# A change to a kernel

A Trainium2 kernel in raw Bass. Each change is traced through the code before it is run; then its result is given, and at the end why.

## The inputs

From the reference program:

~~~python
kernel_name = 'mk_flamingo_gated_d4_seqx_r4_c39a11'
~~~

The reference program's inputs, by name, type and shape:

~~~text
x: float32 [2, 1024, 256]
ctx_1024: float32 [2, 77, 256]
g_xattn: float32 [4]
g_ffn: float32 [4]
L0_ffn_w_gate: float32 [704, 256]
L0_ffn_w_up: float32 [704, 256]
L0_ffn_w_down: float32 [256, 704]
L1_xattn_Wq: float32 [256, 256]
L1_xattn_bq: float32 [256]
L1_xattn_Wk: float32 [256, 256]
L1_xattn_bk: float32 [256]
L1_xattn_Wv: float32 [256, 256]
L1_xattn_bv: float32 [256]
L1_xattn_We: float32 [256, 256]
L1_xattn_be: float32 [256]
L1_ffn_W1: float32 [256, 1024]
L1_ffn_b1: float32 [1024]
L1_ffn_W2: float32 [1024, 256]
L1_ffn_b2: float32 [256]
L2_xattn_ln_gamma: float32 [256]
L2_xattn_ln_beta: float32 [256]
L2_xattn_w_q: float32 [256, 1024]
L2_xattn_w_kv: float32 [256, 2048]
L2_xattn_w_out: float32 [1024, 256]
L2_xattn_b_out: float32 [256]
L2_xattn_gate: float32 [1]
L2_ffn_kernel: float32 [256, 256]
L2_ffn_bias: float32 [256]
L2_ffn_a: float32 [256, 16]
L2_ffn_b: float32 [16, 256]
L3_xattn_Wq: float32 [256, 256]
L3_xattn_bq: float32 [256]
L3_xattn_Wk: float32 [256, 256]
L3_xattn_bk: float32 [256]
L3_xattn_Wv: float32 [256, 256]
L3_xattn_bv: float32 [256]
L3_xattn_Wo: float32 [256, 256]
L3_xattn_bo: float32 [256]
L3_ffn_gate_w: float32 [16, 256]
L3_ffn_w_gate: float32 [16, 256, 128]
L3_ffn_w_up: float32 [16, 256, 128]
L3_ffn_w_down: float32 [16, 128, 256]
L3_ffn_sw_gate: float32 [256, 128]
L3_ffn_sw_up: float32 [256, 128]
L3_ffn_sw_down: float32 [128, 256]
~~~

## The kernel

This version passes the check below. Parts that the changes do not touch are left out, as marked.

~~~python
from contextlib import ExitStack
import concourse.bass as bass
from concourse import mybir
from concourse.alu_op_type import AluOpType as ALU
F32 = mybir.dt.float32
F32R = mybir.dt.float32r
BF16 = mybir.dt.bfloat16
I32 = mybir.dt.int32
ACT = mybir.ActivationFunctionType
AX_X = mybir.AxisListType.X
AX_XY = mybir.AxisListType.XY
RMAX = bass.bass_isa.ReduceOp.max
P = 128
D = 256
KD = D // P
B, S = 2, 1024
T = B * S // P
TB = T // B
SK = 77
H = 16
HK = H * SK
KT = -(-HK // P)
# ... lines 23 to 42 left out
class Count:
    def __init__(self, sem=None):
        self.sem, self.base, self.k, self.odd = sem, 0, 0, 0
# ... lines 46 to 48 left out
    def up(self):
        self.k += 1
        self.odd ^= 1
        return self.n
# ... lines 53 to 64 left out
def wait(eng, sem, value):
    if not (isinstance(value, int) and value <= 0):
        eng.wait_ge(sem, value)
def pipeline(eng, first, step, counts=(), last=T, ahead=2):
    if not counts:
        for s in range(first, last + 1):
            step(s, s % 2)
        return
    trips = (T - 4 - ahead) // 2
    for s in range(first, 4):
        step(s, s % 2)
    def pair(i):
        step(2 * i + 4, 0)
        step(2 * i + 5, 1)
    looped(eng, counts, trips, pair)
    for s in range(4 + 2 * trips, last + 1):
        step(s, s % 2)
def flamingo(nc, x_in, ctx_t, ctx_r, gates, tables, attn_in, bias_rows, fp4_in, ffn1_in, ffn2_in, moe_in,
             v_pairs, out):
    with ExitStack() as stack:
# ... lines 85 to 114 left out
        early, early_at = region("early", 13376)
# ... lines 116 to 118 left out
        def carve(arena, at, shape, dt=F32, rows=P):
# ... lines 120 to 137 left out
        at = [0]
        A[2] = carve(zone2, at, (KD, B * HK))
        Wo[2] = carve(zone2, at, (8, D))
        VO = carve(zone2, at, (B * KT, D))
# ... lines 142 to 148 left out
        for l, at in ((3, [2 * B * HK]), (1, [ZONE13_TEMPS])):
# ... lines 150 to 152 left out
        at = [2 * B * HK]
        wguT = carve(early, at, (KD, 2 * FI))
        wdT = carve(early, at, (FP // P, D))
        FP4_END = at[0]
# ... lines 157 to 175 left out
        bank = [psum[:, 512 * n:512 * n + 512] for n in range(8)]
        def banks_of(first, n, cols):
            return psum[:, 512 * first:512 * (first + n)].rearrange("p (a b) -> p a b", a=n)[:, :, 0:cols]
        ld = {n: sem(f"ld_{n}") for n in ("x0", "x1", "x2", "x3", "ctx", "gate", "masks", "small", "wk2", "wq2", "wv2",
                                          "wo", "bias", "fp4_gate", "fp4_up", "fp4_down", "late", "ffn2",
                                          "shares", *(f"share{n}" for n in range(RING)), "vout", "vin3", "vin1", "out")}
# ... lines 182 to 197 left out
        chain_n = Count(chain)
        pool_chain = sem("pool_chain")
        def link(dve, instruction):
            instruction.then_inc(chain, 1)
            dve.wait_ge(chain, chain_n.up())
        def settle(eng, taken=vector_waits_taken):
            eng.sem_inc(taken, 1)
        def stage_sems(name, *names):
            return {n: sem(f"{name}_{n}") for n in names}
        FRONT = ("stat_ready", "rstd_ready", "xn_ready", "tr_filled", "tr_copied")
        set_s = stage_sems("setup", "filled", "read", "prep", "wq_scaled", "kb_hi_done", "kb_lo_done", "vp_zero",
# ... lines 209 to 231 left out
        def ln_root(pool, t, slot, s):
            wait(pool, s["stat_ready"], t + 1)
            pool.tensor_tensor(rstd[:, slot:slot + 1], ve[:, slot:slot + 1], mhalf[:, 0:1],
                               ALU.pow).then_inc(s["rstd_ready"], 1)
        def ln_apply(dve, t, slot, s, dst):
            wait(dve, s["rstd_ready"], t + 1)
            return dve.tensor_scalar(dst, xt(t), mv[:, slot, 0:1], rstd[:, slot:slot + 1], ALU.subtract,
                                     ALU.mult)
        def ln_apply_one(dve, t, slot, s, dst):
            wait(dve, s["rstd_ready"], t + 1)
# ... lines 242 to 255 left out
        def transposes(pe, s, tr, blocks, banks):
            wait(pe, s["tr_copied"], tr.n - 1)
# ... lines 258 to 263 left out
            last.then_inc(s["tr_filled"], 1)
            tr.up()
        def take(act, s, tr, dst, rows, cols, banks, shape=None):
# ... lines 267 to 269 left out
            act.wait_ge(s["tr_filled"], tr.up())
            act.copy(dst, src).then_inc(s["tr_copied"], 1)
        at = [0]
# ... lines 273 to 284 left out
        at = [common]
        sg = carve(work, at, (2, FI // 2))
        QW = D + FI
        yq = [carve(work, at, (QW,)) for _ in range(2)]
        mq = carve(work, at, (QW,))
        xhq = [carve(work, at, (D + FP,)) for _ in range(2)]
        hqT = carve(work, at, (FP // P, P))
        qsc = [carve(work, at, (64,)) for _ in range(2)]
# ... lines 293 to 295 left out
        at = [2 * D]
# ... lines 297 to 299 left out
        rf = [carve(work, at, (512,)) for _ in range(2)]
        r_hi = [rounded(f"r_hi{k}", work_at, at[0] + 512 * k, [P, 512]) for k in range(2)]
        r_lo = [rounded(f"r_lo{k}", work_at, at[0] + 512 * (2 + k), [P, 512]) for k in range(2)]
        at = [2 * D]
        esg = [carve(work, at, (512,)) for _ in range(2)]
        hf = [carve(work, at, (512,)) for _ in range(2)]
# ... lines 306 to 308 left out
        share = [carve(work, at, (512,)) for _ in range(RING)]
# ... lines 310 to 318 left out
        def setup_layout():
            got = {l: {} for l in (1, 2, 3)}
            def put(l, names, slab, at):
                for name in names:
                    n = H * WIDTH[l] // P
                    shape, rows = {"WqT": ((n, D), P), "Wq": ((KD, 1024), P), "Wk": ((KD, n * P), P),
                                   "Wv": ((KD, n * P), P), "KB": ((B, H * SK), P),
                                   "beta": ((KD,), P), "gsc": ((KD,), P), "qvec": ((KD,), P), "qcol": ((n,), P),
                                   "bv": ((n * P,), SK), "v": ((B, n * P), SK),
                                   "vp": ((B * KT, WIDTH[l]), P)}[name]
                    got[l][name] = carve(slab, at, shape, F32, rows)
            put(2, ("Wq", "Wk"), early, [FP4_END])
            at = [0]
            put(2, ("KB", "WqT", "Wv"), zone13, at)
            put(1, ("vp",), zone13, at)
            put(1, ("WqT", "Wk", "Wv", "v"), zone2, [0])
            at = [zone2_used]
            put(3, ("vp",), zone2, at)
            put(2, ("beta", "gsc", "qvec", "qcol"), zone2, at)
            put(3, ("WqT", "Wk", "bv"), work, [ffn0_end])
            put(3, ("Wv", "v"), late, [0])
            for l in (1, 3):
                got[l]["KB"] = kb_raw[l].rearrange("p (b x) -> p b x", b=B)
                got[l]["qb"] = qb[l][:]
                got[l]["bk"] = bk[l][:]
# ... lines 344 to 351 stand in the diff
        prT0 = carve(work, at, (P,), F32, SK)
        raw_gu = carve(work, at, (11, D))
        aux = [at[0] - 11 * D]
        raw_d = carve(work, at, (2, FP))
        wm = carve(work, at, (4 * D,))
# ... lines 357 to 359 left out
        scratch[1]["bv"] = carve(work, at, (D,), F32, SK)
# ... lines 361 to 369 left out
        def project_keys(pe, dst, l, t):
            b = scratch[l]
# ... lines 372 to 375 left out
        def take_small_keys(act, src, l, t):
            keys = by_batch(src[:, 0:B * SK])
            for j in range(8):
                h = 8 * t + j
                last = act.activation(scratch[l]["KB"][:, :, h * SK:(h + 1) * SK], keys, ACT.Identity,
                                      bias=kbias[l][:, t, j:j + 1], scale=kscale[:, j:j + 1])
            return last
        def take_wide_keys(act, src, t):
            keys = by_batch(src[:, 0:B * SK])
            for j in range(2):
                h = 2 * t + j
                last = act.activation(scratch[2]["KB"][:, :, h * SK:(h + 1) * SK], keys, ACT.Identity,
                                      scale=hmask[64][:, j:j + 1])
            return last
        def turn_small_queries(pe, dst, l):
            for k in range(KD):
                for j in range(KD):
                    last = pe.transpose(dst[:, k * D + j * P:k * D + (j + 1) * P],
                                        scratch[l]["WqT"][:, j, k * P:(k + 1) * P], ident[:])
# ... lines 395 to 397 left out
        def project_small_values(pe, dst, l):
            b = scratch[l]
# ... lines 400 to 407 left out
        def take_small_values(act, src, l):
            return act.copy(scratch[l]["v"], by_batch(src[0:SK, 0:B * D]))
        def project_wide_values(pe, dst, t):
            for k in range(KD):
                last = pe.matmul(dst[:, 0:B * SK], scratch[2]["Wv"][:, k, t * P:(t + 1) * P], ctxT[:, k, :],
                                 start=k == 0, stop=k == KD - 1)
            return last
        def take_wide_values(act, src, t):
            values = by_batch(src[:, 0:B * SK])
            for j in range(2):
                cols = slice((2 * t + j) * SK, (2 * t + j + 1) * SK)
                into = ((v_even[:, :, cols], values),) if t % 2 == 0 else tuple(
                    (v_odd[bb][:, cols], values[:, bb, :]) for bb in range(B))
# ... lines 421 to 432 stand in the diff
            for t in pairs:
                v = v_even[:, bb, a:z] if t % 2 == 0 else v_odd[bb][:, a:z]
                last = pe.matmul(dst[:, 0:D], v, Wo[2][:, t, :], start=t == pairs[0], stop=t == pairs[-1])
            return last
        def take_folded_values(act, src, bb, k):
            return act.copy(VO[:, bb * KT + k, :], src[:, 0:D])
        def query_column(pe, dst):
            b = scratch[2]
# ... lines 441 to 445 left out
        def turn_wide_queries(pe, dst, t):
            for k in range(KD):
                last = pe.transpose(dst[:, k * P:(k + 1) * P], scratch[2]["Wq"][:, k, t * P:(t + 1) * P], ident[:])
            return last
        def fold_keys(pe, dst, m, t):
            b = scratch[2]
            return pe.matmul(dst[:, 0:2 * B * SK], b["WqT"][:, t, m * P:(m + 1) * P],
                             b["KB"][:, :, 2 * t * SK:(2 * t + 2) * SK], start=True, stop=True)
        def take_folded(act, src, m, t):
            return act.copy(by_batch(A[2][:, m, :])[:, :, 2 * t * SK:(2 * t + 2) * SK], by_batch(src[:, 0:2 * B * SK]))
        def prepare_keys(dve):
# ... lines 457 to 460 left out
            last.then_inc(set_s["prep"], 1)
        def prepare_queries(dve):
            b = scratch[2]
            link(dve, dve.scalar_tensor_tensor(b["qvec"], b["gsc"], -1.0 / D, b["beta"], ALU.mult, ALU.add))
            dve.tensor_scalar(b["qvec"], b["qvec"], 0.125, None, ALU.mult)
            dve.tensor_scalar(b["gsc"], b["gsc"], 0.125, None, ALU.mult).then_inc(set_s["prep"], 1)
        def key_split_scalar(act, l):
            act.copy(kb_hi[l][:], kb_raw[l]).then_inc(set_s["kb_hi_done"], 1)
        def key_split_vector(dve, l):
            dve.wait_ge(set_s["kb_hi_done"], 1)
            dve.tensor_tensor(kb_lo[l][:], kb_raw[l], kb_hi[l][:].bitcast(F32),
                              ALU.subtract).then_inc(set_s["kb_lo_done"], 1)
        KEY_PARTS = 4
        def key_split_pool(pool, l, n):
            cols = slice(n * B * HK // KEY_PARTS, (n + 1) * B * HK // KEY_PARTS)
            if n == 0:
                pool.wait_ge(set_s["kb_hi_done"], 2)
            pool.tensor_tensor(kb_lo[l][:, cols], kb_raw[l][:, cols], kb_hi[l][:, cols].bitcast(F32),
                               ALU.subtract).then_inc(set_s["kb_lo_done"], 1)
        VALUE_PARTS = 8
        def value_blocks(pool, l, n):
            b, e = scratch[l], WIDTH[l]
# ... lines 483 to 485 left out
            vb = Vb[l].rearrange("p (b t s e) -> p b t s e", b=B, t=KT, s=3)
            if j < 3:
                ins = pool.tensor_tensor(vb[:, bb, :, j, 0:e], b["vp"][:, bb * KT:(bb + 1) * KT, :],
# ... lines 489 to 491 left out
            ins.then_inc(set_s["vb_ready"], 1)
# ... lines 493 to 506 left out
        def load_small(sp, l, names):
            for name in names:
                sp.dma_start(scratch[l][name], attn_in[l][name]).then_inc(ld["small"], 16)
        def fp4_scale(dve, src, sc, inv, apply=True):
# ... lines 511 to 549 left out
        def quantise_scalar(act, n):
            m = wm[:, 0:fp4_piece(n)[1]]
            act.wait_ge(q_s["m_ready"], n + 1)
            act.activation(m, m, ACT.Relu, bias=minus_magic[:], scale=MAGIC_E2M1).then_inc(q_s["r_ready"], 1)
# ... lines 554 to 587 left out
        def bias_vector(dve):
            dve.wait_ge(q_s["tables"], 2)
            dve.wait_ge(set_s["filled"], GATE_UP_UNITS)
# ... lines 591 to 610 left out
        def add_kernel(dve):
            w = k2.rearrange("p a b -> p (a b)")
            f = W2f.rearrange("p a b -> p (a b)")
            dve.wait_ge(set_s["read"], START_UNITS + 1)
# ... lines 615 to 621 left out
        def expert_place(e):
            return e + NE + 1 - LAST_SPLIT if not isinstance(e, int) or e < LAST_SPLIT else e - LAST_SPLIT
# ... lines 624 to 637 left out
        def split_scalar(act, w, n):
            raw, hi, _ = weight_parts(w, n)
# ... lines 640 to 642 left out
            pool.wait_ge(w_hi_done, HI_BEFORE[w] + n + 1)
            settle(pool, pool_waits_taken)
            pool.tensor_tensor(lo, raw, hi.bitcast(F32), ALU.subtract).then_inc(w_lo_done, 1)
        TR34 = (3, 4)
        UNITS = 6
# ... lines 648 to 658 stand in the diff
        def start_tensor(pe):
            s, tr, un = a_s[0], Count(), Count(set_s["filled"])
            def unit(fill, *args):
# ... lines 662 to 670 stand in the diff
                    unit(project_keys, 1, t - 2)
                if t == 3:
                    unit(turn_small_queries, 1)
                if t == 4:
# ... lines 675 to 700 stand in the diff
                        unit(turn_gate_up, (t - 5) // 3, k)
            xn_unit = 0
            for t in range(-2, T + 1):
                p = t % 2
                if has(t - 1):
# ... lines 706 to 713 left out
                if has(t + 1):
                    pe.wait_ge(s["tr_copied"], last_xn)
                    wait(pe, s["exp_done"], t)
# ... lines 717 to 721 left out
                if has(t - 1):
                    pe.wait_ge(s["tr_copied"], pt_unit)
                    wait(pe, s["y_read"], t - 2)
# ... lines 725 to 729 left out
            for kt in range(0, FP // P, 2):
                unit(turn_down, kt)
            end_stage(pe, "pe")
        def start_scalar(act):
            s, tr, un = a_s[0], Count(), Count(set_s["read"])
            def unit(take_unit, *args):
# ... lines 736 to 744 stand in the diff
                if t in (2, 3):
                    unit(take_small_keys, 1, t - 2)
                if t == 3:
                    unit(take_small_queries, 1)
                if t == 4:
# ... lines 750 to 778 stand in the diff
                if t == 12:
                    act.wait_ge(ld["bias"], 16)
                    act.copy(brow[:], braw).then_inc(q_s["tables"], 1)
            load_gate_up(act, 0, ld["fp4_gate"])
            act.wait_ge(ld["gate"], 16)
            act.activation(tg[:], small[:, 16:25], ACT.Tanh).then_inc(q_s["tables"], 1)
            for t in range(-2, T + 1):
# ... lines 786 to 790 left out
                if has(t):
                    act.wait_ge(s["s_read"], t + 1)
                    act.activation(pr0[p], bank[p][:, 0:SK], ACT.Exp, bias=small[:, p:p + 1]).then_inc(s["exp_done"], 1)
# ... lines 794 to 797 left out
            for kt in range(0, FP // P, 2):
                unit(take_down, kt)
            end_stage(act, "act")
        def start_vector(dve):
            s, tr = a_s[0], Count()
            for t in range(-4, T + 2):
# ... lines 804 to 810 left out
                if has(t + 3):
                    wait(dve, s["tr_copied"], tr.n)
# ... lines 813 to 844 left out
                for _ in range(has(t - 1) + has(t + 2)):
                    tr.up()
            end_stage(dve, "dve")
        def start_pool(pool):
            s = a_s[0]
            for t in range(T):
                ln_root(pool, t, t % 2, s)
                if t == 8:
# ... lines 853 to 862 stand in the diff
            s = a_s[1]
            for t in range(2, T):
                ln_root(pool, t, t % 2, s)
                n = t - 2
# ... lines 867 to 872 left out
        def roots_pool(pool, s, then, behind=None, start=0, pieces=0):
# ... lines 874 to 889 left out
        def value_items(l):
            return [(g, k, max(tile_heads(k)[0], h0), min(tile_heads(k)[1], h1 - 1))
                    for g, (h0, h1) in enumerate(OUT_BANKS[l]) for k in range(KT)
                    if max(tile_heads(k)[0], h0) <= min(tile_heads(k)[1], h1 - 1)]
        def att_tensor(pe, l):
# ... lines 895 to 897 left out
            def scores(t, p, j):
                h0, h1 = SCORE_BANKS[j]
                wait(pe, s["s_read"], 3 * t - 2 + j)
# ... lines 901 to 903 left out
                for k, a, z in parts:
                    for i, (q_, key) in enumerate(three((qT_hi[p], xT_lo[p]), (kb_hi[l], kb_lo[l]))):
# ... lines 906 to 910 left out
            def queries(p, unit):
                pe.wait_ge(s["tr_copied"], unit)
                wait(pe, s["tr_copied"], tr.n - 1)
                dst = bank[TR34[tr.odd]]
# ... lines 915 to 919 left out
                last.then_inc(s["tr_filled"], 1)
                tr.up()
            def project(t, unit):
                pe.wait_ge(s["tr_copied"], unit)
                wait(pe, s["y_read"], t - 2)
# ... lines 925 to 928 left out
            def values(t, p, units):
                v0 = ((t - 1) // TB) * KT * 3 * vw
                chunks = 0
                for g, k, a, z in value_items(l):
                    mine = [w[1] for w in value_items(l) if w[0] == g]
                    h0, a0 = OUT_BANKS[l][g][0], tile_heads(k)[0]
                    if k == mine[0]:
                        wait(pe, s["on_ready"], no * (t - 1) + g - 1)
                    if k // 4 == chunks:
                        pe.wait_ge(s["tr_copied"], units[chunks])
# ... lines 939 to 945 left out
            def step(t, p):
                if has(t):
                    pe.wait_ge(s["tr_copied"], tr.n)
# ... lines 949 to 978 left out
        def att_scalar(act, l):
            s, tr = a_s[l], Count()
            def take_query_high(dst):
                src = bank[TR34[tr.odd]]
                act.wait_ge(s["tr_filled"], tr.up())
# ... lines 984 to 986 left out
            def step(t, p):
# ... lines 988 to 1005 left out
        def att_vector(dve, l):
# ... lines 1007 to 1010 left out
            def take_query_low(dst, hi):
                src = bank[TR34[tr.odd]]
                tr.up()
                dve.wait_ge(s["hi_done"], his.up())
# ... lines 1015 to 1017 left out
                last.then_inc(s["tr_copied"], 1)
            def step(t, p):
# ... lines 1020 to 1069 left out
        def att2_tensor(pe):
            s = a_s[2]
            def scores(t, p, j):
                h0, h1 = SCORE_BANKS[j]
                wait(pe, s["exp_done"], 3 * t - 2 + j)
# ... lines 1075 to 1080 left out
            def turn_probabilities(t, p, j):
                c0, c1 = PT2_CHUNKS[j]
                pe.wait_ge(s["norm_done"], 3 * t + j + 1)
                wait(pe, s["pt_copied"], 3 * t + (0, -1, 1)[j])
# ... lines 1085 to 1088 left out
            def outputs(t, p):
                wait(pe, s["y_read"], t - 1)
# ... lines 1091 to 1099 left out
            def step(t, p):
# ... lines 1101 to 1119 left out
        def att2_scalar(act):
            s = a_s[2]
            nmx = small[:, 32:48]
            def take_probabilities(t, p, j):
                c0, c1 = PT2_CHUNKS[j]
                if j == 0:
                    wait(act, s["y_ready"], t - 1)
# ... lines 1127 to 1136 left out
            def step(t, p):
# ... lines 1138 to 1148 left out
        def att2_vector(dve):
# ... lines 1150 to 1168 left out
            def step(t, p):
# ... lines 1170 to 1195 left out
            pipeline(dve, -2, step, [(chain_n, 2 * (6 + 2 + 1))], T + 1, AHEAD)
            end_stage(dve, "dve")
        HALF = FI // 2
        TR45 = (4, 5)
        def ffn0_tensor(pe):
            s, tr = f_s[0], Count()
            def step(t, p):
                units = []
                xq_unit = tr.n
                if has(t - 2):
                    if isinstance(t, int) and t == 2:
                        pe.wait_ge(pads_zero, 2)
                    pe.wait_ge(s["scaled"], t + 2)
                    for c0, c1 in ((0, 4), (4, 6)):
                        transposes(pe, s, tr, [(xhq[p][:, D + k * P:D + (k + 1) * P], P) for k in range(c0, c1)], TR45)
                        units.append(tr.n)
                if has(t + 1):
                    pe.wait_ge(s["tr_copied"], xq_unit)
                    for c in range(4):
                        if c == 0:
                            wait(pe, s["silu_done"], t + 1)
                        if c == 2:
                            wait(pe, s["h_done"], t + 1)
# ... lines 1219 to 1223 left out
                if has(t - 2):
                    wait(pe, s["y_read"], t - 3)
                    for k in range(FP // P):
                        pe.wait_ge(s["tr_copied"], units[k // 4])
# ... lines 1228 to 1230 left out
                if has(t + 2):
                    pe.wait_ge(s["scaled"], t + 3)
                    transposes(pe, s, tr, [(xhq[1 - p][:, k * P:(k + 1) * P], P) for k in range(KD)], TR45)
                if isinstance(t, int) and 0 <= t < 4:
                    if t == 0:
                        pe.wait_ge(ld["small"], 16 * (6 + 4))
                    wait(pe, s["tr_copied"], tr.n - 1)
                    dst = bank[TR45[tr.odd]]
                    last = (project_keys(pe, dst, 3, t) if t < 2 else turn_small_queries(pe, dst, 3) if t == 2
# ... lines 1240 to 1250 stand in the diff
            def step(t, p):
                if has(t - 2):
                    for c0, c1 in ((0, 4), (4, 6)):
                        take(act, s, tr, hqT[:, c0:c1, :], P, (c1 - c0) * P, TR45, c1 - c0)
                if has(t) or has(t + 3):
                    a, z = 0 if has(t + 3) else D, QW if has(t) else D
                    act.wait_ge(s["m_ready"], t + 4)
                    act.activation(mq[:, a:z], mq[:, a:z], ACT.Relu, bias=minus_magic[:],
                                   scale=MAGIC_E2M1).then_inc(s["r_ready"], 1)
                if has(t + 1):
                    wait(act, s["h_done"], t + 1)
                    act.wait_ge(s["gu_ready"], 2 * t + 3)
                    act.activation(sg, banks_of(0, 2, HALF), ACT.Silu).then_inc(s["silu_done"], 1)
                if has(t + 4):
                    slot = p
                    act.wait_ge(s["nmr_ready"], t + 5)
                    wait(act, s["scaled"], t + 3)
                    act.activation(yq[1 - p][:, 0:D], xt(t + 4), ACT.Identity, bias=nmr[:, slot:slot + 1],
                                   scale=rstd[:, slot:slot + 1]).then_inc(s["xn_ready"], 1)
                if has(t + 2):
                    take(act, s, tr, xnT[p], P, D, TR45, KD)
                if isinstance(t, int) and 0 <= t < 4:
                    src = bank[TR45[tr.odd]]
                    act.wait_ge(s["tr_filled"], tr.up())
                    last = (take_small_keys(act, src, 3, t) if t < 2 else take_small_queries(act, src, 3) if t == 2
                            else take_small_values(act, src, 3))
                    last.then_inc(s["tr_copied"], 1)
# ... lines 1278 to 1288 stand in the diff
            s, tr = f_s[0], Count()
            def step(t, p):
                if isinstance(t, int) and t == T + 2:
                    lead_vector(dve, a_s[1])
                for _ in range(2 * has(t - 2)):
                    tr.up()
# ... lines 1295 to 1319 left out
                if has(t) or has(t + 3):
                    dve.wait_ge(s["r_ready"], t + 4)
                    link(dve, dve.scalar_tensor_tensor(y, m, MAGIC_E2M1, y, ALU.add, ALU.add))
                    link(dve, dve.scalar_tensor_tensor(y, y, MAGIC_E2M1, m, ALU.subtract, ALU.subtract))
                    wait(dve, s["tr_copied"], tr.n)
                    dve.tensor_tensor(xhq[p][:, a:z].rearrange("p (a b) -> p a b", b=QB), y3,
                                      sc[:, :, None].to_broadcast([P, n, QB]), ALU.mult).then_inc(s["scaled"], 1)
                if has(t + 2):
# ... lines 1328 to 1341 stand in the diff
            for q in xhq:
                pool.memset(q[:, D + FI:D + FP], 0.0).then_inc(pads_zero, 1)
            def step(t, p):
                if has(t + 5) and not led(t + 5):
                    ln_root(pool, t + 5, 1 - p, s)
            pipeline(pool, -3, step, [(Count(), 0)], T + 1, 5)
# ... lines 1348 to 1350 left out
        def group_transposes(pe, s, tr, t, j):
            pe.wait_ge(s["xn_ready"], t + 1)
            wait(pe, s["tr_copied"], tr.n)
            for k in range(KD):
                last = pe.transpose(bank[5][:, k * P:(k + 1) * P], xn[j % 2][:, k * P:(k + 1) * P], ident[:])
            last.then_inc(s["tr_filled"], 1)
            tr.up()
# ... lines 1358 to 1363 left out
        def roots_groups(pool, s, behind, extra=None, then=None):
            for t in range(2 * GT):
                if not led(t):
                    ln_root(pool, t, t % GT, s)
                for w, n in behind.get(t, ()):
# ... lines 1369 to 1383 left out
        def ffn1_tensor(pe):
# ... lines 1385 to 1387 left out
            def up(g, at, m, first=False):
                if first:
                    pe.wait_ge(w_lo_done, LO_BEFORE["W12"] + 2 * m + 1)
                wait(pe, s["relu_done"], NM1 * g + m - 1)
                passes = [(w, a, k) for w, a in ((w12_hi, xg_hi), (w12_hi, xg_lo), (w12_lo, xg_hi))
                          for k in range(KD)]
                for n, (w, a, k) in enumerate(passes):
                    last = pe.matmul(bank[m % 2][:], w[:, k * 1024 + m * P:k * 1024 + (m + 1) * P],
                                     a[:, k, bass.ds(at, 512)], start=n == 0, stop=n == len(passes) - 1)
                last.then_inc(s["h_ready"], 1)
            def down(g, m, first=False):
# ... lines 1399 to 1401 left out
                if m == 0:
                    wait(pe, s["y_read"], GT * g)
# ... lines 1404 to 1415 left out
            def group(g, at, front, first=False):
                pe.wait_ge(s["tr_copied"], tr.n)
# ... lines 1418 to 1429 left out
            product_ab(pe, bank[2]).then_inc(set_s["filled"], 1)
            group(G - 1, (G - 1) % 2 * 512, False)
            pe.wait_ge(q_s["gw"], 1)
            turn_router(pe, bank[3]).then_inc(set_s["filled"], 1)
# ... lines 1434 to 1436 left out
        def ffn1_scalar(act):
            s, tr = f_s[1], Count()
            def take_tile(at, j):
                act.wait_ge(s["tr_filled"], tr.up())
                act.copy(xg_hi[:, :, bass.ds(at + j * P, P)], bank[5][:, 0:D].rearrange("p (a b) -> p a b", a=KD)
                         ).then_inc(s["x_hi_done"], 1)
            def unit(g, m):
                n = NM1 * g + m + 1
                wait(act, s["lo_done"], n - 2)
                act.wait_ge(s["h_ready"], n)
                act.activation(rf[m % 2], bank[m % 2][:], ACT.Relu, bias=b1c[:, m:m + 1]).then_inc(s["relu_done"], 1)
                wait(act, s["h_used"], n - 2)
                act.wait_ge(s["relu_done"], n)
                act.copy(r_hi[m % 2][:], rf[m % 2]).then_inc(s["hi_done"], 1)
# ... lines 1451 to 1466 left out
            act.wait_ge(set_s["filled"], START_UNITS + 1)
            act.copy(W2f, bank[2].rearrange("p (a b) -> p a b", a=KD)).then_inc(set_s["read"], 1)
            group(G - 1, None, False, range(NM1, 2 * NM1))
            act.wait_ge(set_s["filled"], START_UNITS + 2)
            act.copy(gwT[:], bank[3][:, 0:KD * NE].rearrange("p (a b) -> p a b", a=KD))
            end_stage(act, "act")
        def ffn1_vector(dve):
            s = f_s[1]
            def side(g1, at, m):
                if m <= GT and not (isinstance(g1, int) and g1 == 0 and m < 2):
                    group_front_vector(dve, s, m, g1 * GT)
                if 2 <= m < GT + 2:
# ... lines 1479 to 1481 left out
                    dve.tensor_tensor(xg_lo[:, :, cols], bank[5][:, 0:D].rearrange("p (a b) -> p a b", a=KD),
                                      xg_hi[:, :, cols].bitcast(F32), ALU.subtract).then_inc(s["tr_copied"], 1)
# ... lines 1484 to 1513 left out
        def ffn2_tensor(pe):
            s, tr = f_s[2], Count()
            def step(t, p):
# ... lines 1517 to 1519 left out
                if has(t):
                    pe.wait_ge(s["tr_copied"], tr.n - 1 if has(t + 1) else tr.n)
                    wait(pe, s["y_read"], t - 1)
# ... lines 1523 to 1528 left out
        def ffn2_scalar(act):
            s, tr = f_s[2], Count()
            def step(t, p):
                if has(t + 1):
                    wait(act, s["y_ready"], t)
# ... lines 1534 to 1536 left out
        def ffn2_vector(dve):
            s = f_s[2]
            def step(t, p):
                if isinstance(t, int) and t == T:
                    dve.wait_ge(s["tr_filled"], T)
                    lead_vector(dve, a_s[3])
                if has(t + 1) and not led(t + 2):
                    wait(dve, s["tr_filled"], t)
# ... lines 1545 to 1562 left out
        def moe_tensor(pe):
            s, tr = f_s[3], Count()
            def side(g1, e):
                if e in XT_AT:
                    group_transposes(pe, s, tr, g1 * GT + e - 2, e - 2)
                if e == LG_AT:
                    pe.wait_ge(s["tr_copied"], tr.n)
# ... lines 1570 to 1574 left out
                    last.then_inc(s["tr_filled"], 1)
                    tr.up()
                if e == BT_AT:
                    pe.wait_ge(s["tr_copied"], tr.n)
# ... lines 1579 to 1582 left out
                    last.then_inc(s["tr_filled"], 1)
                    tr.up()
                if e == CT_AT:
                    pe.wait_ge(s["comb_ready"], g1 + 1)
                    pe.wait_ge(s["tr_copied"], tr.n)
                    for j in range(GT):
                        last = pe.transpose(bank[5][0:NE, j * P:(j + 1) * P], comb[:, j, :], ident[:])
                    last.then_inc(s["tr_filled"], 1)
                    tr.up()
            def gate_up(g, e):
# ... lines 1593 to 1595 left out
                for which, freed in ((0, "silu_done"), (1, "u_read")):
                    wait(pe, s[freed], prev_unit(g, e))
# ... lines 1598 to 1602 left out
            def down(g, e):
                pe.wait_ge(s["h_ready"], NU * g + e + 1)
                if e == 0:
                    wait(pe, s["y_read"], GT * g)
# ... lines 1607 to 1634 left out
        def moe_scalar(act):
            s, tr = f_s[3], Count()
            def side(g1, e):
                if e in XT_AT:
                    t = g1 * GT + e - 2
                    act.wait_ge(s["tr_filled"], tr.up())
                    act.copy(x_hi[:, :, bass.ds(t * P, P)], bank[5][:, 0:D].rearrange("p (a b) -> p a b", a=KD)
                             ).then_inc(s["x_hi_done"], 1)
                if e == LG_AT:
                    act.wait_ge(s["tr_filled"], tr.up())
                    act.copy(lgT, bank[5][0:NE, :]).then_inc(s["tr_copied"], 1)
                if e == BT_AT:
                    act.wait_ge(s["tr_filled"], tr.up())
                    act.copy(lg, bank[5][:, 0:GT * NE].rearrange("p (a b) -> p a b", a=GT)
                             ).then_inc(s["tr_copied"], 1)
# ... lines 1650 to 1652 left out
                if e == CT_AT:
                    act.wait_ge(s["tr_filled"], tr.up())
                    act.copy(combT, bank[5][0:NE, :]).then_inc(s["tr_copied"], 1)
            def unit(g, e):
                n = NU * g + e + 1
                wait(act, s["h_done"], prev_unit(g, e))
                act.wait_ge(s["gu_ready"], n)
                act.activation(esg[e % 2], bank[e % 2][:], ACT.Silu).then_inc(s["silu_done"], 1)
                act.wait_ge(s["h_done"], n)
                wait(act, s["h_used"], n - (3 if e < 2 else NU if e == NE else 2))
                act.copy(h_hi[slot(e)][:], hf[e % 2]).then_inc(s["hi_done"], 1)
# ... lines 1664 to 1676 left out
        def moe_vector(dve):
# ... lines 1678 to 1680 left out
            def side(g1, e):
                if e - 1 in XT_AT:
# ... lines 1683 to 1685 left out
                    dve.tensor_tensor(x_lo[:, :, cols], bank[5][:, 0:D].rearrange("p (a b) -> p a b", a=KD),
                                      x_hi[:, :, cols].bitcast(F32), ALU.subtract).then_inc(s["tr_copied"], 1)
# ... lines 1688 to 1694 left out
                if e == Z_AT:
                    dve.wait_ge(s["rn_ready"], g1 + 1)
                    dve.wait_ge(s["tr_copied"], 7 * g1 + 6)
# ... lines 1698 to 1715 left out
            def unit(g, e, between):
                n = NU * g + e + 1
                dve.wait_ge(s["silu_done"], n)
                ins = dve.tensor_tensor(esg[e % 2] if e < NE else hf[0], bank[2 + e % 2][:], esg[e % 2], ALU.mult)
                ins.then_inc(s["u_read"], 1)
                dve.wait_ge(s["u_read"], n)
                if e < NE:
                    dve.wait_ge(ld[f"share{e % RING}"], 16 * (NE // RING) * g + 16 * (e // RING) + 16)
                    dve.tensor_tensor(hf[e % 2], share[e % RING], esg[e % 2], ALU.mult).then_inc(s["h_done"], 1)
                else:
                    dve.sem_inc(s["h_done"], 1)
                between()
                dve.wait_ge(s["hi_done"], n)
                dve.tensor_tensor(h_lo[slot(e)][:], hf[e % 2], h_hi[slot(e)][:].bitcast(F32),
                                  ALU.subtract).then_inc(s["h_ready"], 1)
# ... lines 1731 to 1748 left out
        def moe_sync(sp):
            s = f_s[3]
            for g in range(G):
                sp.wait_ge(s["tr_copied"], 7 * g + 7)
# ... lines 1753 to 1761 left out
        def moe_pool_extra(pool):
            s = f_s[3]
            def extra(g):
                wait(pool, s["n2_ready"], g + 1)
# ... lines 1766 to 1769 left out
        def _(sp):
# ... lines 1771 to 1785 left out
            sp.dma_start(scratch[2]["Wk"], attn_in[2]["Wk"]).then_inc(ld["wk2"], 16)
            load_x(2)
            for name in ("Wq", "beta", "gsc"):
                sp.dma_start(scratch[2][name], attn_in[2][name]).then_inc(ld["wq2"], 16)
            load_x(3)
            sp.dma_start(raw_d[:, :, 0:FI], fp4_in[2]).then_inc(ld["fp4_down"], 16)
            sp.dma_start(scratch[2]["Wv"], attn_in[2]["Wv"]).then_inc(ld["wv2"], 16)
            sp.dma_start(braw, bias_rows).then_inc(ld["bias"], 16)
            sp.dma_start(b1c[:], ffn1_in[2]).then_inc(ld["wo"], 16)
            for l in (1, 2):
                sp.dma_start(Wo[l], attn_in[l]["Wo"]).then_inc(ld["wo"], 16)
            sp.wait_ge(set_s["vp_zero"], 1)
            sp.wait_ge(set_s["read"], VALUES1_UNIT)
            store_values(sp, 1)
            load_pairs(sp, 1)
            sp.wait_ge(ld["wo"], 16 * 3)
            end_stage(sp, "sp")
            load_small(sp, 3, ("WqT", "Wk", "Wv", "bv"))
            sp.dma_start(Wo[3], attn_in[3]["Wo"]).then_inc(ld["wo"], 16)
            sp.wait_ge(ld["wo"], 16 * 4)
            sp.wait_ge(set_s["vp_zero"], 5)
            sp.wait_ge(f_s[0]["tr_copied"], FFN0_VALUES)
# ... lines 1808 to 1815 left out
            for _ in range(2):
                end_stage(sp, "sp")
            sp.dma_start(ew_raw, moe_in[1]).then_inc(ld["late"], 16)
            for _ in range(2):
# ... lines 1820 to 1825 left out
        def _(pe):
# ... lines 1827 to 1836 left out
        def _(act):
# ... lines 1838 to 1846 left out
        def _(dve):
# ... lines 1848 to 1855 left out
        def zero_pads(pool):
            for q in prob:
                pool.memset(q[:, HK:KT * P], 0.0).then_inc(pads_zero, 1)
        @block.gpsimd
        def _(pool):
            pool.memset(mhalf[:], -0.5)
            pool.memset(minus_magic[:], -MAGIC_E2M1)
            pool.memset(ones3[:], 0.0).then_inc(pool_chain, 1)
            pool.wait_ge(pool_chain, 1)
# ... lines 1865 to 1872 stand in the diff
            ffn0_pool(pool)
            zero_pads(pool)
            att1_pool(pool)
            roots_groups(pool, f_s[1], {t: [("W12", 2 * t), ("W12", 2 * t + 1)] for t in range(NM1)},
                         then=a_s[2])
# ... lines 1878 to 1883 left out
def kernel(**inputs):
# ... lines 1885 to 1901 left out
    pair = np.arange(KT * P).reshape(KT, P)
    first = np.array([tile_heads(t)[0] for t in range(KT)])
# ... lines 1904 to 1919 left out
    def attention(l, wq, wk, wv, wo, **more):
        got = {"WqT": dram(f"WqT{l}", by_partition(wq.T)), "Wk": dram(f"Wk{l}", by_partition(wk)),
               "Wv": dram(f"Wv{l}", by_partition(wv)), "Wo": dram(f"Wo{l}", by_partition(wo))}
# ... lines 1923 to 1964 left out
~~~

## The check

Each version is built for the chip and then run in the instruction-level simulator with its race detector on. The run must end, and the outputs must be finite and agree with the reference within bounds. A version can fail by a data race, a semaphore race, a deadlock, NaN or inf, wrong values, a read of memory that it has not written, or a refusal by the build. The simulator fills memory that was never written with NaN and refuses most reads of bytes that still belong to an earlier tile.

## Change 1, to the kernel above

~~~diff
--- before.py
+++ after.py
@@ -344,8 +344,8 @@
             return got
         scratch = setup_layout()
         VP = KT * P
-        v_even = early[:, FP4_END:FP4_END + B * VP].rearrange("p (b x) -> p b x", b=B)
-        v_odd = (early[:, FP4_END + B * VP:FP4_END + (B + 1) * VP],
+        v_even = VO[:, KT:, :].rearrange("p a b -> p (a b)").rearrange("p (b x) -> p b x", b=B)
+        v_odd = (early[:, FP4_END + 8 * D:FP4_END + 8 * D + VP],
                  zone13[:, 2 * B * HK + B * KT * 3 * VW[3] + 4 * D:][:, 0:VP])
         at = [4 * D]
         pr0 = [carve(work, at, (SK,)) for _ in range(2)]
@@ -421,12 +421,6 @@
                 for dst, part in into:
                     last = act.activation(dst, part, ACT.Identity, scale=hmask[64][:, j:j + 1])
             return last
-        VO_FIRST, VO_UNITS = 4, 2
-        def vo_unit(t, i):
-            n = VO_UNITS * (t - VO_FIRST) + i
-            return n // KT, n % KT
-        def vo_units(t):
-            return VO_UNITS if not isinstance(t, int) or 0 <= t - VO_FIRST < B * KT // VO_UNITS else 0
         def fold_values(pe, dst, bb, k):
             a, z = k * P, (k + 1) * P
             pairs = range(a // (2 * SK), min(7, (z - 1) // (2 * SK)) + 1)
@@ -648,11 +642,14 @@
         AHEAD = 3
         SETUP_BANKS = (2, 5)
         VALUES1_UNIT = 4
-        FOLDS = {10: 2, 11: 3, 12: 4, 13: 4, 14: 3}
-        VALUES = {14: 1, 15: 4, 16: 3}
-        TURNED_UNITS = 4 + 8 + 1 + 8 + 4
-        GATE_UP_UNITS = TURNED_UNITS + FOLDS[10] + FOLDS[11] + 2
-        START_UNITS = 4 + 8 + 1 + 8 + 16 + 8 + 6 + 3
+        KEYS = {5: 3, 6: 5}
+        TURNS = {8: 4, 9: 4}
+        VALUES = {9: 2, 10: 6}
+        OUTS = {11: 4, 12: 3, 13: 3, 14: 3, 15: 3, 16: 4}
+        FOLDS = {12: 3, 13: 3, 14: 3, 15: 4, 16: 3}
+        KEYS_UNITS = 4 + 8 + 2
+        GATE_UP_UNITS = KEYS_UNITS + 1 + 8 + 2 + 8 + OUTS[11] + 2
+        START_UNITS = 4 + 8 + 1 + 8 + 16 + 8 + 20 + 6 + 3
         LAST_STEP = T
         def part_steps(t):
             return range((t - 1) * NPARTS // T, t * NPARTS // T) if 1 <= t <= T else range(0)
@@ -662,9 +659,8 @@
                 wait(pe, set_s["read"], un.n - 1)
                 fill(pe, bank[SETUP_BANKS[un.n % 2]], *args).then_inc(set_s["filled"], 1)
                 un.up()
-            folds = wide = 0
+            count = dict.fromkeys(("keys", "turns", "values", "folds", "outs"), 0)
             def setup_units(t):
-                nonlocal folds, wide
                 if t == 2:
                     pe.wait_ge(ld["small"], 16 * 6)
                 if t in (2, 3):
@@ -675,26 +671,32 @@
                     unit(project_small_values, 1)
                 if t == 5:
                     pe.wait_ge(ld["wk2"], 16)
-                if t in (5, 6, 7):
-                    for j in range(3 * t - 15, min(8, 3 * t - 12)):
-                        unit(project_keys, 2, j)
+                for _ in range(KEYS.get(t, 0)):
+                    unit(project_keys, 2, count["keys"])
+                    count["keys"] += 1
                 if t == 7:
                     pe.wait_ge(ld["wq2"], 16 * 3)
                     pe.wait_ge(set_s["prep"], 2)
                     unit(query_column)
                 if t == 8:
                     pe.wait_ge(set_s["wq_scaled"], KD)
-                if t in (8, 9, 10):
-                    for j in range(3 * t - 24, min(8, 3 * t - 21)):
-                        unit(turn_wide_queries, j)
-                for _ in range(FOLDS.get(t, 0)):
-                    unit(fold_keys, folds // 8, folds % 8)
-                    folds += 1
-                if t == 14:
+                for _ in range(TURNS.get(t, 0)):
+                    unit(turn_wide_queries, count["turns"])
+                    count["turns"] += 1
+                if t == 9:
                     pe.wait_ge(ld["wv2"], 16)
                 for _ in range(VALUES.get(t, 0)):
-                    unit(project_wide_values, wide)
-                    wide += 1
+                    unit(project_wide_values, count["values"])
+                    count["values"] += 1
+                for _ in range(FOLDS.get(t, 0)):
+                    unit(fold_keys, count["folds"] // 8, count["folds"] % 8)
+                    count["folds"] += 1
+                if t == 11:
+                    pe.wait_ge(ld["wo"], 16 * 3)
+                    pe.wait_ge(set_s["read"], KEYS_UNITS + 1 + 8 + 2 + 8)
+                for _ in range(OUTS.get(t, 0)):
+                    unit(fold_values, count["outs"] // KT, count["outs"] % KT)
+                    count["outs"] += 1
                 if t in (5, 8, 11):
                     pe.wait_ge(q_s["ready"], (t - 2) // 3)
                     for k in range(KD):
@@ -736,9 +738,8 @@
                 act.wait_ge(set_s["filled"], un.n + 1)
                 take_unit(act, bank[SETUP_BANKS[un.n % 2]], *args).then_inc(set_s["read"], 1)
                 un.up()
-            folds = wide = 0
+            count = dict.fromkeys(("keys", "turns", "values", "folds", "outs"), 0)
             def setup_units(t):
-                nonlocal folds, wide
                 b = scratch[2]
                 if t == 2:
                     act.wait_ge(set_s["prep"], 1)
@@ -750,29 +751,32 @@
                     unit(take_small_values, 1)
                     act.wait_ge(set_s["read"], un.n)
                     key_split_scalar(act, 1)
-                if t in (5, 6, 7):
-                    for j in range(3 * t - 15, min(8, 3 * t - 12)):
-                        unit(take_wide_keys, j)
+                for _ in range(KEYS.get(t, 0)):
+                    unit(take_wide_keys, count["keys"])
+                    count["keys"] += 1
                 if t == 7:
                     unit(lambda act, src: act.copy(b["qcol"], src[:, 0:8]))
                     act.wait_ge(set_s["read"], un.n)
                     for k in range(KD):
                         act.activation(b["Wq"][:, k, :], b["Wq"][:, k, :], ACT.Identity,
                                        scale=b["gsc"][:, k:k + 1]).then_inc(set_s["wq_scaled"], 1)
-                if t in (8, 9, 10):
-                    for j in range(3 * t - 24, min(8, 3 * t - 21)):
-                        unit(lambda act, src, j: act.activation(b["WqT"][:, j, :], src[:, 0:D], ACT.Identity,
-                                                                bias=b["qcol"][:, j:j + 1]), j)
-                if t == 10:
+                for _ in range(TURNS.get(t, 0)):
+                    unit(lambda act, src, j: act.activation(b["WqT"][:, j, :], src[:, 0:D], ACT.Identity,
+                                                            bias=b["qcol"][:, j:j + 1]), count["turns"])
+                    count["turns"] += 1
+                if t == 9:
+                    act.wait_ge(set_s["vp_zero"], 4)
+                for _ in range(VALUES.get(t, 0)):
+                    unit(take_wide_values, count["values"])
+                    count["values"] += 1
+                if t == 12:
                     act.wait_ge(ld["vout"], 32)
                 for _ in range(FOLDS.get(t, 0)):
-                    unit(take_folded, folds // 8, folds % 8)
-                    folds += 1
-                if t == 14:
-                    act.wait_ge(set_s["vp_zero"], 4)
-                for _ in range(VALUES.get(t, 0)):
-                    unit(take_wide_values, wide)
-                    wide += 1
+                    unit(take_folded, count["folds"] // 8, count["folds"] % 8)
+                    count["folds"] += 1
+                for _ in range(OUTS.get(t, 0)):
+                    unit(take_folded_values, count["outs"] // KT, count["outs"] % KT)
+                    count["outs"] += 1
                 if t in (5, 8, 11):
                     for k in range(KD):
                         unit(take_gate_up, (t - 5) // 3, k)
@@ -853,10 +857,9 @@
                     pool.wait_ge(ld["masks"], 16 * 5)
                 if t >= 8:
                     value_blocks(pool, 1, t - 8)
-            pool.wait_ge(set_s["filled"], TURNED_UNITS)
-            pool.memset(v_even, 0.0).then_inc(set_s["vp_zero"], 1)
-            for v in v_odd:
-                pool.memset(v, 0.0).then_inc(set_s["vp_zero"], 1)
+                if t == 11:
+                    pool.wait_ge(set_s["filled"], KEYS_UNITS)
+                    pool.memset(v_odd[0], 0.0).then_inc(set_s["vp_zero"], 1)
             lead_pool(pool, f_s[0])
             end_stage(pool, "pool")
         def att1_pool(pool):
@@ -1240,11 +1243,7 @@
                             else project_small_values(pe, dst, 3))
                     last.then_inc(s["tr_filled"], 1)
                     tr.up()
-                for i in range(vo_units(t)):
-                    wait(pe, s["tr_copied"], tr.n - 1)
-                    fold_values(pe, bank[TR45[tr.odd]], *vo_unit(t, i)).then_inc(s["tr_filled"], 1)
-                    tr.up()
-            pipeline(pe, -2, step, (), T + 1)
+            pipeline(pe, -2, step, [(tr, 6)], T + 1, 3)
             end_stage(pe, "pe")
         def ffn0_scalar(act):
             s, tr = f_s[0], Count()
@@ -1278,11 +1277,7 @@
                 if isinstance(t, int) and t == 2:
                     act.wait_ge(s["tr_copied"], tr.n)
                     key_split_scalar(act, 3)
-                for i in range(vo_units(t)):
-                    src = bank[TR45[tr.odd]]
-                    act.wait_ge(s["tr_filled"], tr.up())
-                    take_folded_values(act, src, *vo_unit(t, i)).then_inc(s["tr_copied"], 1)
-            pipeline(act, -4, step, (), T + 1)
+            pipeline(act, -4, step, [(tr, 6)], T + 1, 3)
             end_stage(act, "act")
         NH, NX = FI // QB, D // QB
         def ffn0_vector(dve):
@@ -1328,14 +1323,12 @@
                     tr.up()
                 if isinstance(t, int) and 0 <= t < 4:
                     tr.up()
-                for _ in range(vo_units(t)):
-                    tr.up()
                 if has(t + 5):
                     slot = 1 - p
                     dve.wait_ge(s["rstd_ready"], t + 6)
                     dve.scalar_tensor_tensor(nmr[:, slot:slot + 1], mv[:, slot, 0:1], -1.0, rstd[:, slot:slot + 1],
                                              ALU.mult, ALU.mult).then_inc(s["nmr_ready"], 1)
-            pipeline(dve, -5, step, [(tr, 6 + 2 * VO_UNITS), (chain_n, 2 * (4 + 2 + 2))], T + 2, 5)
+            pipeline(dve, -5, step, [(tr, 6), (chain_n, 2 * (4 + 2 + 2))], T + 2, 5)
             end_stage(dve, "dve")
         def ffn0_pool(pool):
             s = f_s[0]
@@ -1865,8 +1858,9 @@
             for r in range(3):
                 pool.memset(ones3[32 * r:32 * r + 1, :], 1.0).then_inc(pool_chain, 1)
             pool.memset(scratch[1]["vp"][64:128], 0.0).then_inc(set_s["vp_zero"], 1)
+            pool.memset(v_even, 0.0).then_inc(set_s["vp_zero"], 1)
+            pool.memset(v_odd[1], 0.0).then_inc(set_s["vp_zero"], 1)
             pool.wait_ge(pool_chain, 4)
-            pool.wait_ge(set_s["vp_zero"], 1)
             start_pool(pool)
             pool.memset(scratch[3]["vp"][64:128], 0.0).then_inc(set_s["vp_zero"], 1)
             pool.wait_ge(set_s["vp_zero"], 5)
~~~

### Trace

1. The diff, hunk by hunk.
- Layout: `v_even` moves into `VO[:, KT:, :]`; `v_odd[0]` moves to `early` at `FP4_END + 8 * D`.
- `vo_unit`, `vo_units` are removed.
- New tables `KEYS`, `TURNS`, `VALUES`, `OUTS`, `FOLDS`; new `KEYS_UNITS`, `GATE_UP_UNITS`, `START_UNITS`.
- `start_tensor` and `start_scalar`: units are rescheduled; `fold_values` and `take_folded_values` move into setup, banks 2 and 5, semaphores `filled`, `read`, `wo`, `vp_zero`, `vout`.
- `start_pool`: one memset of `v_odd[0]` at t == 11 replaces three at the end.
- `ffn0_tensor`, `ffn0_scalar`, `ffn0_vector`: VO units leave; PE and ACT become looped.
- GpSimd preamble: two memsets are added, `pool.wait_ge(set_s["vp_zero"], 1)` is removed.

2. Sizes. T = 16, HK = 1232, KT = 10, VP = 1280, D = 256. `VO` is 20 blocks of 256; `VO[:, 10:, :]` holds 2560 = B * VP elements, so the rearrange fits. `v_even` batch 0 occupies VO blocks 10 to 14, batch 1 blocks 15 to 19.

3. Unit numbers per step, same order on PE and ACT. t=2: 1; t=3: 2, 3; t=4: 4; t=5: keys 5 to 7, gate 8, 9; t=6: keys 10 to 14; t=7: 15; t=8: turns 16 to 19, gate 20, 21; t=9: turns 22 to 25, values 26, 27; t=10: values 28 to 33; t=11: outs 34 to 37, gate 38, 39; t=12: folds 40 to 42, outs 43 to 45; t=13 to 16 add 6, 6, 7, 7, reaching 71; three `turn_down` units give 74. `KEYS_UNITS` = 14, the read wait is 14+1+8+2+8 = 33, `GATE_UP_UNITS` = 39, `START_UNITS` = 74. All four match. `OUTS` sums to 20 and `FOLDS` to 16.

4. Does `take_folded_values` overwrite `v_even` before it is read? Out n writes block n. Outs 0 to 9 write blocks 0 to 9, outside `v_even`. Outs 10 to 14 overwrite batch 0 after all batch 0 folds; the ACT unit waits `filled >= un.n + 1`, which covers every earlier fill. Out (1, k) reads `v_even[:, 1, 128k:128k+128]`, in block 15 + k // 2, and writes block 10 + k. Block 15 is written at k = 5 and read at k = 0, 1; block 17 written at k = 7, read at k = 4, 5; block 18 written at k = 8, read at k = 6, 7; block 19 written at k = 9, read at k = 8 and 9. For k = 9, `pairs = range(1152 // 154, 8)` is pair 7 only, odd, so it reads `v_odd`; the write follows fills 8 and 9 through the `filled` wait. No read meets an overwritten block.

5. `v_odd[0]` against `scratch[2]` in `early`. `Wq` is (KD, 1024) = 2048 elements from `FP4_END`; `Wk` follows with 2048. `8 * D` = 2048, so `v_odd[0]` lies over the first 1280 of `Wk` and ends inside it. The last reader of `Wk` is unit 14, and `pool.wait_ge(set_s["filled"], KEYS_UNITS)` precedes the memset. `Wq`, still read until unit 25, is untouched. Closed.

6. The `vp_zero` counts. Pool increments: `vp` memset, `v_even`, `v_odd[1]`, then `v_odd[0]`, then `scratch[3]["vp"]`; total 5 as before. `act.wait_ge(set_s["vp_zero"], 4)` needs all four issued so far, and the fifth comes after `end_stage(pool, "pool")`. The waits for 5 still need all five. The wait for 1 is different. SP runs `sp.wait_ge(set_s["vp_zero"], 1)`, then `store_values(sp, 1)` and `load_pairs(sp, 1)`, which needs the memset of `scratch[1]["vp"][64:128]` done. Before the change, `pool.wait_ge(set_s["vp_zero"], 1)` stood right after that memset, so value 1 was a fenced point: every later increment came after it. Now three memsets increment back to back with only `pool.wait_ge(pool_chain, 4)` behind them, which counts the `ones3` memsets.

7. Can another increment meet the wait for 1? The Trainium skill, "GPSIMD Engine Reference", states that the queue is served per core and that consecutive Pool instructions are no barrier between cores, but an instruction completes only when all eight cores have finished it, idle cores included. Each core takes the `vp` memset before the `v_even` memset, so the second cannot complete while a core has yet to run the first. Whether write drain and the semaphore update keep that order, the Trainium skill does not say. Every increment comes from one engine in one stream, and `sp.wait_ge(set_s["read"], VALUES1_UNIT)` follows; the first increment is that of the `vp` memset on the per-core order. The suspicion weakens but is the least firmly closed so far.

8. Is the early memset of `v_even` safe in zone2? `A[2]` takes 2 * 2464 = 4928 elements, `Wo[2]` 2048, so VO starts at 6976 and `v_even` spans 9536 to 12096. Layer 1 scratch at zone2 offset 0: with `bv` carved as D, n * P = 256: `WqT` 512, `Wk` 512, `Wv` 512, `v` 512, ending at 2048. It overlaps `A[2]` only. `act.wait_ge(ld["vout"], 32)` at t = 12 precedes the first `take_folded`, unit 40. No overlap with `v_even`.

9. `v_odd[1]` in zone13, zeroed now at the start. Setup puts `KB` 2464, `WqT` 2048, `Wv` 2048 there, ending at 6560, then layer 1 `vp` (20, 16) to 6880. `v_odd[1]` starts at 2464 + 60 * VW[3] + 1024; `VW[3]` and the rest of the zone13 layout are left out. The removed `pool.wait_ge(set_s["filled"], TURNED_UNITS)` covered the readers of `Wq` and `Wk`; the old memset already ran with `KB`, `WqT`, `Wv` live, since folds and values came later. Overlap with `vp` cannot be computed from the printed lines.

10. Deadlock? ACT at t = 9 waits for the pool at t == 11, which needs `stat_ready >= 12` and `filled >= 14`. Unit 14 is at t = 6. `start_vector` runs from t = -4 and handles tile t + 3 after `wait(dve, s["tr_copied"], tr.n)`; PE turns tile t + 2 at step t. Root 11 is needed at vector step 8, statistics at step 7 or 8, whose waits cover copies of ACT steps up to 7. ACT step 9 is later, so the printed waits form no cycle. Where `setup_units` is called is left out. `pe.wait_ge(ld["wo"], 16 * 3)` counts three DMAs issued before any SP wait; the fourth follows `end_stage(sp, "sp")`.

11. Order of data. `fold_values` reads all value units: `read >= 33` stands before out 34. ACT's writes come after `vp_zero >= 4`, so the zeros reach PE through ACT. `fold_keys` at unit 40 waits `read >= 39`... `un.n - 1` is 38 there, which still covers turns up to 25. `project_wide_values` follows `wv2`.

12. The looped ffn0. With ahead 3: trips = (16 - 4 - 3) // 2 = 4, looped t = 4 to 11, tail 12 to 17. `has(t + 4)` peaks at 15 and `has(t - 2)` starts at 2, all valid. Per step `tr` rises by 2 + 1 = 3, so 6 per pair, even, and `tr.odd` repeats. The vector count drops to 6 alike. The special steps 0 to 3 stay unrolled, guarded by `isinstance(t, int)`. `units[k // 4]` and `xq_unit` come from `tr.n` in the same step. `xt(t + 4)` takes a loop value, as `ln_apply` does in looped vector stages. `looped` itself is left out.

13. Weighing. All counts agree, the aliasing of VO is ordered by `filled`, and no certain fault appears. The riskiest new access is the overwrite of `v_even` by `take_folded_values`, closed by `act.wait_ge(set_s["filled"], un.n + 1)`. The possible fault ranked first is the unfenced wait for `vp_zero >= 1`, a semaphore race; after it, a race from the early memsets. The forecast is a pass, with moderate confidence.

Verdict before the run: it passes the check (chance of passing: 60 in 100).

### Result

The version failed with a data race.

~~~text
RaceCondition: Serialization hazard (Pool instruction with Q7 core 0 writing SBUF partitions 32-47 then Pool instruction with Q7 core 2 writing SBUF partitions 32-47): the earlier instruction is Pool instruction #9 and engine Pool is only synchronized with Pool instructions through #7 when the current instruction issues; two Q7 cores both reading, or both writing, the same 16 SBUF partitions at the same time can corrupt data and hang the Pool engine (seen on trn2 hardware). Make the Pool engine wait for the earlier instruction's completion before it issues the current one.
Earlier instruction:
I-11655 :  PL Memset out=[dt.bfloat16@ones3_set+4096:[[128, 1], [1, 128]]] mode=Const constant=16256  update:S[pool_chain]++1
Current instruction:
I-11658 :  PL Memset out=[dt.float32@zone2_set+9536:[[13056, 128], [1, 2560]]] mode=Const constant=0  update:S[setup_vp_zero]++1
~~~

## Trying a fix

The earlier memset is the `ones3` row of r = 1: offset 4096 is 32 rows of 128, so Q7 core 0 writes partitions 32-47. The current one is `v_even` at `zone2_set+9536`, on all 128 partitions, where core 2 writes them. Pool is synchronized through #7, the zero memset of `ones3`, and #9 is this row. The change put `v_even` before `pool.wait_ge(pool_chain, 4)`. The same slip waits behind it: `scratch[1]["vp"][64:128]` starts at partition 64, so its cores 0 to 3 write 64-127, which cores 4 to 7 write for `v_even`; the change deleted the wait for `vp_zero` 1. The repair tried here puts both waits before the first full memset. Placed there, they also cover `v_odd[1]` and keep later increments behind the `vp` memset that SP waits for.

~~~diff
--- before.py
+++ after.py
@@ -1859,7 +1859,8 @@
                 pool.memset(ones3[32 * r:32 * r + 1, :], 1.0).then_inc(pool_chain, 1)
             pool.memset(scratch[1]["vp"][64:128], 0.0).then_inc(set_s["vp_zero"], 1)
+            pool.wait_ge(pool_chain, 4)
+            pool.wait_ge(set_s["vp_zero"], 1)
             pool.memset(v_even, 0.0).then_inc(set_s["vp_zero"], 1)
             pool.memset(v_odd[1], 0.0).then_inc(set_s["vp_zero"], 1)
-            pool.wait_ge(pool_chain, 4)
             start_pool(pool)
             pool.memset(scratch[3]["vp"][64:128], 0.0).then_inc(set_s["vp_zero"], 1)
~~~

Both waits count only memsets issued before them, so they add no deadlock and leave the total of `vp_zero` at five. They finish every memset that starts at partition 32 or 64 before a full one begins, and they fence the value that SP waits for. The remaining risk is a second fault in the change, hidden so far: the early zeroing of `v_odd[1]` in `zone13`, whose layout is partly left out, or the newly looped steps. A pass is more likely than not. Chance of passing: 77 in 100.

The patched version passed the check.

The pass confirms the pair in the message. The patch cures it with completion waits (the version was not run on a chip) and gives up only the overlap of these memsets. The wait for `vp_zero` 1, which restores a deleted line, was not tested alone. "before the first full memset" is too wide: the memsets of `mhalf` and `minus_magic` are full and earlier, so the place is before the first full one after the `ones3` rows. "every memset that starts at partition 32 or 64" is too wide as well: `scratch[3]["vp"][64:128]` starts at partition 64 and is issued after `start_pool`. What orders it behind the full memset of `v_odd[0]` is not in the printed lines.

## Why change 1 failed

Two Q7 cores may not both write, or both read, the same 16 SBUF partitions at once, even in different tensors; the rule comes from the message. The Trainium skill, "GPSIMD Engine Reference", adds that consecutive Pool instructions are no barrier between cores. In the passing kernel the `vp` `[64:128]` memset alone stood between the `ones3` rows and the two waits, so nothing full-width issued unfenced. The message says the hazard can corrupt data and hang the Pool engine, as seen on trn2.

The trace in hindsight. No step compared the two added memsets with the `ones3` memsets in front of them. Step 6 saw the spot, "three memsets increment back to back with only `pool.wait_ge(pool_chain, 4)` behind them", but read it as a counting matter. Step 7 cited the warning that Pool instructions are no barrier between cores and used it only for completion order. Step 8 closed the `v_even` memset on byte ranges: "No overlap with `v_even`".

The unchecked assumption was that Pool writes to different tensors cannot conflict. The last hunk, with the context above it, showed writes that start at partitions 32 and 64, then a 128-partition memset ahead of the wait.

The counts 14, 33, 39, 74 and offset 9536 are right. Step 4 lists block 19 as read at k = 9, but only k = 8 reads it, as the step's own next sentence implies. Step 9 starts `v_odd[1]` at 2464 + 60 * VW[3] + 1024, but `2 * B * HK` is 4928, so the start is 5952 + 60 * VW[3]; whether it meets `vp` depends on `VW[3]`, which is not printed.

Step 13 ranked first the unfenced `vp_zero >= 1`. The patched version fences it; whether it would have fired was not run. The second, "a race from the early memsets", named the right instructions, but steps 8 and 9 had looked only for overlapping bytes, so its "no certain fault appears" and the forecast of a pass were wrong.

To carry over. When a GpSimd instruction is added or moved ahead of a wait, list the start partition and span of every operand of the earlier GpSimd compute instructions whose completion no wait has covered yet. Two writes, or two reads, that put different Q7 cores on the same 16 partitions, as different start partitions can, need a completion wait or an explicit drain between them, even in different tensors.
